# A change to a kernel

A Trainium2 kernel in Tile. Each change is traced through the code before it is run; then its result is given, and at the end why.

## The inputs

From the reference program:

~~~python
kernel_name = 'mk_sandwich_d1_jaxref_r8_07be8e'
~~~

The reference program's inputs, by name, type and shape:

~~~text
L0_attn_hidden_states: float32 [8, 512, 128]
L0_attn_Wq: float32 [256, 128]
L0_attn_Wk: float32 [256, 128]
L0_attn_Wv: float32 [1024, 128]
L0_attn_Wo: float32 [128, 1024]
L0_attn_g_weight: float32 [64]
L0_ffn_Wqkv: float32 [6, 128, 3072]
L0_ffn_q_scale: float32 [6, 64]
L0_ffn_k_scale: float32 [6, 64]
L0_ffn_Wo: float32 [6, 1024, 128]
L0_ffn_ln_g: float32 [6, 128]
L0_ffn_ln_b: float32 [6, 128]
L0_ffn_W1: float32 [6, 128, 682]
L0_ffn_b1: float32 [6, 682]
L0_ffn_W2: float32 [6, 341, 128]
L0_ffn_b2: float32 [6, 128]
~~~

## The kernel

This version passes the check below. Lines that stand in the diff are not repeated here, as marked.

~~~python
from contextlib import ExitStack
import concourse.bass as bass
import concourse.tile as tile
from concourse import mybir
from concourse._compat import with_exitstack
from concourse.masks import make_identity
F32 = mybir.dt.float32
BF16 = mybir.dt.bfloat16
AF = mybir.ActivationFunctionType
ALU = mybir.AluOpType
AX = mybir.AxisListType
PSUM = bass.MemoryType.PSUM
P = 128
DM = 128
H = 16
FD = 16
HD = 64
W = 32
NEG = -(2.0**100)
EPS = 1e-5
@with_exitstack
def sandwich_kernel(ctx: ExitStack, tc: tile.TileContext, ins: dict, out: bass.AP):
    nc = tc.nc
    x_d = ins["L0_attn_hidden_states"]
    B, N, _ = x_d.shape
    NB = N // P
    assert B >= 2
    DEPTH = ins["L0_ffn_Wqkv"].shape[0]
    INNER = H * HD
    DI = ins["L0_ffn_W2"].shape[1]
    CH = [(c, min(P, DI - c)) for c in range(0, DI, P)]
    NCH = len(CH)
    const = ctx.enter_context(tc.tile_pool(name="const", bufs=1))
    ident = const.tile([P, P], F32, tag="ident", name="ident")
    make_identity(nc, ident)
    identb = const.tile([P, P], BF16, tag="identb", name="identb")
    nc.vector.tensor_copy(identb, ident)
    eps = const.tile([P, 1], F32, tag="eps", name="eps")
    nc.vector.memset(eps, EPS)
    dram = ctx.enter_context(tc.tile_pool(name="dram", bufs=1, space=bass.MemoryType.DRAM))
    x1 = [dram.tile([P, NB, DM], F32, tag=f"x1_{b}", name=f"x1_{b}") for b in range(B)]
# ... lines 42 to 51 stand in the diff
        nc.tensor.transpose(ps[:cols, :rows], src, ident[:rows, :rows])
    tables, exps, divisions = [], [], []
    def log_and_exp(behind):
        ld = nc.scalar.preload_act_table_set("natural_log_exp_and_others")
        if behind is not None:
            issue_behind(ld, behind)
        tables.append(ld)
    def gelu_only():
        ld = nc.scalar.preload_act_table_set("gelu_and_others")
        issue_behind(ld, exps[-1])
        tables.append(ld)
    def issue_behind(later, earlier):
        tc.add_manual_dep(
            later.ins, earlier.ins.name,
            mybir.DependencyInfo(mybir.DependencyClass.NoSync, mybir.DependencyReason.DATA),
            reason="order on an engine",
        )
    def inverse_root(dst, src, bias=0.0):
        ln = nc.scalar.activation(dst, src, AF.Ln, bias=bias)
        issue_behind(ln, tables[-1])
        exps.append(nc.scalar.activation(dst, dst, AF.Exp, scale=-0.5))
    def layer_norm(pool, dst, src, nb, by_log=False):
        st = pool.tile([P, nb, 6], F32, tag="ln_st", name="ln_st")
        mv = pool.tile([P, nb, 2], F32, tag="ln_mv", name="ln_mv")
        rs = pool.tile([P, nb], F32, tag="ln_rs", name="ln_rs")
        for j in range(nb):
            nc.vector.bn_stats(st[:, j, :], src[:, j, :])
        for j in range(nb):
            nc.vector.bn_aggr(mv[:, j, :], st[:, j, :])
        if by_log:
            inverse_root(rs, mv[:, :, 1], eps)
        else:
            nc.vector.tensor_scalar(rs, mv[:, :, 1], EPS, None, ALU.add)
            nc.scalar.activation(rs, rs, AF.Sqrt)
            nc.vector.reciprocal(rs, rs)
        for j in range(nb):
# ... lines 88 to 339 stand in the diff
            wqkv, ins["L0_ffn_Wqkv"][l].rearrange("p (t s c) -> p t s c", t=3, s=2)
        )
        wo = wl.tile([P, NP, DM], F32, tag="wo", name=f"wo_{l}")
        nc.sync.dma_start(wo, ins["L0_ffn_Wo"][l].rearrange("(c p) d -> p c d", p=P))
        w1 = wl.tile([P, 2 * DI], F32, tag="w1", name=f"w1_{l}")
        nc.sync.dma_start(w1, ins["L0_ffn_W1"][l])
        w2 = wl.tile([P, NCH, DM], F32, tag="w2", name=f"w2_{l}")
        for c, (c0, cn) in enumerate(CH):
            nc.sync.dma_start(w2[:cn, c, :], ins["L0_ffn_W2"][l, c0 : c0 + cn, :])
        tab = wl.tile([P, 4, NB, HD], F32, tag="tab", name=f"tab_{l}")
        for s in range(2):
            sc = qks[:, s, l, :]
            nc.gpsimd.tensor_tensor(
                tab[:, 2 * s], rot[:, 2 * s], sc.unsqueeze(1).to_broadcast([P, NB, HD]), ALU.mult
            )
            for a, o in ((0, HF), (HF, 0)):
                nc.gpsimd.tensor_tensor(
                    tab[:, 2 * s + 1, :, a : a + HF],
                    rot[:, 2 * s + 1, :, a : a + HF],
                    sc[:, o : o + HF].unsqueeze(1).to_broadcast([P, NB, HF]),
                    ALU.mult,
                )
        return dict(wqkv=wqkv, wo=wo, w1=w1, w2=w2, tab=tab)
    def proj(u, s):
        L, b, j = u["L"], u["b"], u["j"]
        wqkv, tab = L["wqkv"], L["tab"]
        lhs = state[b][:, j * P : (j + 1) * P]
        if s == 0:
            u["ss"] = f2.tile([P, 2, H], F32, tag="ss", name="ss")
            u["qk"] = f2.tile([P, 2, H, 2, HF], F32, tag="qk", name="qk")
        ss, qk = u["ss"], u["qk"]
        ps = psum.tile([P, 2, H, HF], F32, tag="mm", name="mm")
        for a in range(2):
            nc.tensor.matmul(
                ps[:, a].rearrange("p h d -> p (h d)"), lhs, wqkv[:, s, a, :], start=True, stop=True
            )
        sq = f2.tile([P, H, 2, HF], F32, tag="sq", name="sq")
        t1 = f2.tile([P, 2, H, HF], F32, tag="t1", name="t1")
        t2 = f2.tile([P, 2, H, HF], F32, tag="t2", name="t2")
        def turned(a):
            nc.vector.tensor_tensor(
                t2[:, a], ps[:, 1 - a],
                tab[:, 2 * s + 1, j, HF * a : HF * (a + 1)].unsqueeze(1).to_broadcast([P, H, HF]),
                ALU.mult,
            )
        def straight():
            nc.vector.tensor_tensor(
                t1, ps,
                tab[:, 2 * s, j, :].rearrange("p (a d) -> p a d", a=2).unsqueeze(2)
                .to_broadcast([P, 2, H, HF]),
                ALU.mult,
            )
        def squared(a):
            nc.scalar.activation(sq[:, :, a, :], ps[:, a], AF.Square)
        turned(0)
        turned(1)
        straight()
        squared(0)
        squared(1)
        u["sq"] = sq
        if s == 0:
            sum_squares(u, 0)
        nc.gpsimd.tensor_tensor(qk[:, s].rearrange("p h a d -> p a h d"), t1, t2, ALU.add)
    def sum_squares(u, s):
        su = nc.vector.tensor_reduce(
            u["ss"][:, s], u["sq"].rearrange("p h a d -> p h (a d)"), AX.X, ALU.add
        )
        if s == 1 and divisions:
            issue_behind(su, divisions[-1])
    def unit_length(u):
        ss, qk = u["ss"], u["qk"]
        inverse_root(ss, ss)
        nc.gpsimd.tensor_scalar(ss, ss, 1e12, None, ALU.min)
        for i in range(2):
            t = qk[:, i].rearrange("p h a d -> p h (a d)")
            nc.gpsimd.tensor_tensor(
                t, t, ss[:, i, :].unsqueeze(2).to_broadcast([P, H, HD]), ALU.mult
            )
    def values(u):
        L, b, j = u["L"], u["b"], u["j"]
        lhs = state[b][:, j * P : (j + 1) * P]
        v0 = f3.tile([P, 2, 512], F32, tag="v0", name="v0")
        ps = psum.tile([P, 2, 512], F32, tag="mm", name="mm")
        for p in range(2):
            nc.tensor.matmul(ps[:, p, :], lhs, L["wqkv"][:, 2, p, :], start=True, stop=True)
        nc.scalar.copy(v0, ps)
        v2 = f2.tile([P, 4, 512], F32, tag="v2", name="v2")
        for p in range(2):
            if j == 0:
                nc.gpsimd.memset(v2[HD * p : HD * p + W, 0, :], 0.0)
            else:
                nc.sync.dma_start(v2[HD * p : HD * p + W, 0, :], u["B"]["v0"][P - W : P, p, :])
            nc.sync.dma_start(v2[HD * p + W : HD * (p + 1), 0, :], v0[0:W, p, :])
            for w in range(1, 4):
                nc.sync.dma_start(
                    v2[HD * p : HD * (p + 1), w, :], v0[W * (w - 1) : W * (w + 1), p, :]
                )
        u["B"]["v0"] = v0
        u["v2"] = v2
    def by_features(u, c):
        j, qk, B_ = u["j"], u["qk"], u["B"]
        if c == 0:
            u["qT"] = f1.tile([P, NP, P], F32, tag="qT", name="qT")
            if j == 0:
                B_["kT"] = f2.tile([P, NP, W + P], F32, tag="kT", name="kT")
                nc.gpsimd.memset(B_["kT"][:, :, :W], 0.0)
            u["kT"] = B_["kT"]
        for s in range(2):
            ps = psum.tile([P, 4, P], F32, tag="tr", name="tr")
            for i in range(4):
                h0 = 2 * (c + i)
                transposed(ps[:, i, :], qk[:, s, h0 : h0 + 2].rearrange("p h a d -> p (h a d)"), P, P)
            dst = u["qT"][:, c : c + 4, :] if s == 0 else u["kT"][:, c : c + 4, W:]
            with tc.high_priority():
                nc.scalar.copy(dst, ps)
        if c == NP - 4 and j < NB - 1:
            B_["kT"] = f2.tile([P, NP, W + P], F32, tag="kT", name="kT")
            nc.gpsimd.tensor_copy(B_["kT"][:, :, :W], u["kT"][:, :, P:])
    def scores(u):
        qT, kT = u["qT"], u["kT"]
        mk = mask0 if u["j"] == 0 else mask
        sp = psum.tile([P, 2, NP, 2 * W], F32, tag="s", name="sp", bufs=1)
        for p in range(2):
            nc.tensor.matmul(
                sp[:, p], identb, mk.unsqueeze(1).to_broadcast([P, NP, 2 * W]),
                start=True, stop=False, skip_group_check=True,
            )
        for pair in range(NP):
            for w in range(4):
                for p in range(2):
                    nc.tensor.matmul(
                        sp[W * w : W * (w + 1), p, pair, :],
                        qT[HD * p : HD * (p + 1), pair, W * w : W * (w + 1)],
                        kT[HD * p : HD * (p + 1), pair, W * w : W * (w + 2)],
                        start=False, stop=True, skip_group_check=True,
                    )
        mx = f2.tile([P, 2, NP], F32, tag="mx", name="mx")
        with tc.high_priority():
            nc.vector.tensor_reduce(mx, sp, AX.X, ALU.max, negate=True)
        pe = f2.tile([P, NP, 2, 2 * W], F32, tag="pe", name="pe")
        for pair in range(NP):
            for p in range(2):
                ex = nc.scalar.activation(
                    pe[:, pair, p, :], sp[:, p, pair, :], AF.Exp, bias=mx[:, p, pair : pair + 1]
                )
                issue_behind(ex, tables[-1])
        exps.append(ex)
        su = f2.tile([P, NP, 2], F32, tag="su", name="su")
        nc.vector.tensor_reduce(su, pe, AX.X, ALU.add)
        nc.vector.reciprocal(su, su)
        u["pe"], u["su"] = pe, su
    def by_keys(u):
        pe = u["pe"]
        u["pT"] = pT = f1.tile([P, NP, P], F32, tag="pT", name="pT")
        for c in range(0, NP, 4):
            ps = psum.tile([P, 4, P], F32, tag="tr", name="tr")
            for i in range(4):
                transposed(ps[:, i, :], pe[:, c + i].rearrange("p a k -> p (a k)"), P, P)
            with tc.high_priority():
                nc.scalar.copy(pT[:, c : c + 4, :], ps)
    def weigh_values(u):
        v2, pT, su = u["v2"], u["pT"], u["su"]
        po = psum.tile([P, 2, NP, HD], F32, tag="s", name="po", bufs=1)
        for pair in range(NP):
            for w in range(4):
                for p in range(2):
                    r = slice(HD * p, HD * (p + 1))
                    nc.tensor.matmul(
                        po[W * w : W * (w + 1), p, pair, :],
                        pT[r, pair, W * w : W * (w + 1)],
                        v2[r, w, HD * pair : HD * (pair + 1)],
                        start=True, stop=True,
                    )
        u["on"] = on = f1.tile([P, NP, 2, HD], F32, tag="on", name="on")
        with tc.high_priority():
            dv = nc.vector.tensor_tensor(
                on.rearrange("t c p d -> t p c d"), po,
                su.rearrange("t c p -> t p c").unsqueeze(3).to_broadcast([P, 2, NP, HD]), ALU.mult,
            )
        divisions.append(dv)
    def out_by_features(u):
        on = u["on"]
        u["oT"] = oT = f1.tile([P, NP, P], F32, tag="oT", name="oT")
        for c in range(0, NP, 4):
            ps = psum.tile([P, 4, P], F32, tag="tr", name="tr")
            for i in range(4):
                transposed(ps[:, i, :], on[:, c + i].rearrange("p a d -> p (a d)"), P, P)
            with tc.high_priority():
                nc.scalar.copy(oT[:, c : c + 4, :], ps)
    def out_project(u):
        L, b, j, oT = u["L"], u["b"], u["j"], u["oT"]
        py = psum.tile([P, P], F32, tag="tr", name="py")
        for c in range(NP):
            nc.tensor.matmul(py, L["wo"][:, c, :], oT[:, c, :], start=(c == 0), stop=(c == NP - 1))
        for a in range(2):
            r = slice(HD * a, HD * (a + 1))
            sl = state[b][r, j * P + a : (j + 1) * P + a]
            with tc.high_priority():
                nc.vector.tensor_tensor(sl, py[r], sl, ALU.add)
    def feed_norm(u):
        b = u["b"]
        ps = psum.tile([P, NB, P], F32, tag="mm", name="nx")
        for j in range(NB):
            transposed(ps[:, j, :], state[b][:, j * P : (j + 1) * P], P, P)
        u["xn"] = xn = f1.tile([P, NB, DM], F32, tag="xn", name="xn")
        layer_norm(f2, xn, ps, NB, by_log=True)
    def feed_hidden(u, c):
        L, l, xnT, gT = u["L"], u["l"], u["xnT"], u["gT"]
        w1 = L["w1"]
        c0, cn = CH[c]
        pg = psum.tile([P, 2, N], F32, tag="mm", name="mm")
        nc.tensor.matmul(pg[:cn, 0], w1[:, DI + c0 : DI + c0 + cn], xnT, start=True, stop=True)
        nc.tensor.matmul(pg[:cn, 1], w1[:, c0 : c0 + cn], xnT, start=True, stop=True)
        ge = f2.tile([P, N], F32, tag="ge", name="ge")
        gelu = nc.scalar.activation(ge[:cn], pg[:cn, 0], AF.Gelu, bias=b1_c[:cn, NCH + c, l : l + 1])
        with tc.high_priority():
            nc.vector.scalar_tensor_tensor(
                gT[:cn, c, :], pg[:cn, 1], b1_c[:cn, c, l : l + 1], ge[:cn], ALU.add, ALU.mult
            )
        issue_behind(gelu, tables[-1])
        if c == NCH - 1:
            log_and_exp(gelu)
    def feed_first(u):
        l, xn = u["l"], u["xn"]
        ps = psum.tile([P, NB, P], F32, tag="tr", name="tr")
        for j in range(NB):
            transposed(ps[:, j, :], xn[:, j, :], P, P)
        u["xnT"] = xnT = f1.tile([P, N], F32, tag="xnT", name="xnT")
        with tc.high_priority():
            nc.vector.tensor_scalar(
                xnT, ps.rearrange("p a b -> p (a b)"), g_c[:, l : l + 1], b_c[:, l : l + 1], ALU.mult, ALU.add
            )
    def feed_middle(u):
        u["gT"] = f1.tile([P, NCH, N], F32, tag="gT", name="gT")
        for c in range(NCH):
            feed_hidden(u, c)
    def feed_last(u):
        L, l, b, gT = u["L"], u["l"], u["b"], u["gT"]
        py = psum.tile([P, N], F32, tag="mm", name="py")
        for c, (c0, cn) in enumerate(CH):
            nc.tensor.matmul(
                py, L["w2"][:cn, c, :], gT[:cn, c, :], start=(c == 0), stop=(c == NCH - 1)
            )
        last = l == DEPTH - 1
        if last:
            fs = f1.tile([P, N], F32, tag="xnT", name="fs")
        for a in range(2):
            r = slice(HD * a, HD * (a + 1))
            sl = state[b][r, a : N + a]
            nc.vector.scalar_tensor_tensor(
                fs[r] if last else sl, py[r], b2_c[r, l : l + 1], sl, ALU.add, ALU.add
            )
        if last:
            ps = psum.tile([P, NB, P], F32, tag="tr", name="tr")
            for j in range(NB):
                transposed(ps[:, j, :], fs[:, j * P : (j + 1) * P], P, P)
            fo = f1.tile([P, NB, DM], F32, tag="xn", name="fo")
            layer_norm(f2, fo, ps, NB, by_log=True)
            xr = f1.tile([P, NB, DM], F32, tag="xr", name="xr")
            nc.sync.dma_start(xr, x1[b])
            nc.gpsimd.tensor_tensor(fo, fo, xr, ALU.add)
            nc.sync.dma_start(out[b].rearrange("(n p) d -> p n d", p=P), fo)
    log_and_exp(None)
    units = []
    for l in range(DEPTH):
        for b in range(B):
            whole = {}
            units += [dict(l=l, b=b, j=j, B=whole) for j in range(NB)]
    layers = {}
# ... lines 609 to 615 stand in the diff
                if u["l"] not in layers:
                    layers[u["l"]] = load_layer(u["l"])
                u["L"] = layers[u["l"]]
            gelus = 0 <= t - 5 < len(units) and units[t - 5]["j"] == NB - 1
            if gelus:
                gelu_only()
            at(t, 0, proj, 0)
            at(t, 3, out_project)
            at(t, 0, proj, 1)
            at(t, 2, by_keys)
            at(t, 0, values)
            at(t, 1, by_features, 0)
            at(t, 2, weigh_values)
            at(t, 0, sum_squares, 1)
            if not gelus:
                at(t, 0, unit_length)
            at(t, 1, by_features, 4)
            at(t, 3, feed_norm, ends=True)
            at(t, 4, feed_first, ends=True)
            at(t, 5, feed_middle, ends=True)
            if gelus:
                at(t, 0, unit_length)
# ... lines 638 to 643 stand in the diff
    half = np.arange(0, HD, 2, dtype=f)
    inv_freq = f(1.0) / f(10000.0) ** (half / f(HD))
    t = np.arange(n, dtype=f)
    ang = t[:, None] * inv_freq[None, :]
    base = (half + f(0.4 * HD)) / f(1.4 * HD)
    power = (t - f(n // 2)) / f(W // 2)
    scale = base[None, :] ** power[:, None]
    scale = np.concatenate([scale, scale], -1)
    cos = np.concatenate([np.cos(ang), np.cos(ang)], -1)
# ... lines 653 to 658 stand in the diff
    "L0_ffn_W1", "L0_ffn_b1", "L0_ffn_W2", "L0_ffn_b2",
]
def kernel(**inputs):
    import numpy as np
    import concourse.bacc as bacc
    from concourse.bass_utils import run_bass_kernel_spmd
    nc = bacc.Bacc("TRN2", target_bir_lowering=False, num_devices=1)
    given = {name: np.ascontiguousarray(inputs[name]) for name in _INS}
    w = given["L0_ffn_Wqkv"]
    d, m, _ = w.shape
    w = w.reshape(d, m, 3, H * HD)
    wq = w[:, :, :2].reshape(d, m, 2, H, 2, HD // 2).transpose(0, 1, 2, 4, 3, 5).reshape(d, m, 2, H * HD)
# ... lines 671 to 676 stand in the diff
        aps[name] = nc.dram_tensor(
            f"in_{name}_dram", a.shape, mybir.dt.from_np(a.dtype), kind="ExternalInput"
        ).ap()
    shape = given["L0_attn_hidden_states"].shape
    out = nc.dram_tensor("out_0_dram", shape, F32, kind="ExternalOutput").ap()
    with tile.TileContext(nc) as tc:
        sandwich_kernel(tc, aps, out)
    r = run_bass_kernel_spmd(nc, [arrays], core_ids=[0])
    return r.results[0]["out_0_dram"]
~~~

## The check

Each version is built for the chip and then run in the instruction-level simulator with its race detector on. The run must end, and the outputs must be finite and agree with the reference within bounds. A version can fail by a data race, a semaphore race, a deadlock, NaN or inf, wrong values, a read of memory that it has not written, or a refusal by the build. The simulator fills memory that was never written with NaN and refuses most reads of bytes that still belong to an earlier tile. Tile gives a tile its slot at its first write; tiles of one tag take their slots in the order in which the code first writes them, while other ready work may be reordered; a deadlock over slots is found when the kernel is built. The race detector takes semaphore waits and drains, with what follows from them, as order. Queue order serves between TensorE's matmuls and transposes, except in the row-tile case below; on another engine it does not order a compute instruction's write after an earlier compute instruction's read, whatever the distance. It also counts as data races, when nothing orders them, two engines on one PSUM bank and 32-partition quadrant, reads included; two matmuls from different row tiles of one tiling mode into one bank and quadrant; and two Pool instructions in which different Q7 cores both read or both write the same 16 partitions, the cores being counted from each operand's start partition. A wait on an engine's compute instruction covers its earlier compute instructions. Most reads of SBUF or PSUM bytes last written under another tensor's name are refused, padding included.

## Change 1, to the kernel above

~~~diff
--- before.py
+++ after.py
@@ -42,10 +42,11 @@
     state = [const.tile([P, N + 1], F32, tag=f"state_{b}", name=f"state_{b}") for b in range(B)]
     for b in range(B):
         nc.vector.memset(state[b][HD:P, 0:1], 0.0)
-    g_c = const.tile([P, DEPTH], F32, tag="g_c", name="g_c")
-    b_c = const.tile([P, DEPTH], F32, tag="b_c", name="b_c")
-    b2_c = const.tile([P, DEPTH], F32, tag="b2_c", name="b2_c")
-    b1_c = const.tile([P, 2 * NCH, DEPTH], F32, tag="b1_c", name="b1_c")
+    NV = 3 * DEPTH + 2 * NCH * DEPTH
+    vec = const.tile([P, NV + 1], F32, tag="vec", name="vec")
+    g_c, b_c, b2_c = (vec[:, i * DEPTH : (i + 1) * DEPTH] for i in range(3))
+    b1_c = vec[:, 3 * DEPTH : NV].rearrange("p (c l) -> p c l", l=DEPTH)
+    gw = vec[:, NV : NV + 1]
     mask = const.tile([P, 2 * W], BF16, tag="mask", name="mask")
     mask0 = const.tile([P, 2 * W], BF16, tag="mask0", name="mask0")
     def transposed(ps, src, rows, cols):
@@ -88,252 +89,227 @@
             nc.vector.tensor_scalar(
                 dst[:, j, :], src[:, j, :], mv[:, j, 0:1], rs[:, j : j + 1], ALU.subtract, ALU.mult
             )
-    with tc.tile_pool(name="w1st", bufs=1) as wp, tc.tile_pool(name="a2", bufs=2) as a2, tc.tile_pool(
-        name="a3", bufs=3
-    ) as a3, tc.tile_pool(name="psum1", bufs=2, space=PSUM) as psum:
-        xin = {}
-        def load_x(b):
-            xin[b] = a3.tile([P, NB, DM], F32, tag="xin", name=f"xin_{b}")
-            nc.sync.dma_start(xin[b], x_d[b].rearrange("(n p) d -> p n d", p=P))
-        w_nat = {}
-        for nm in ("Wq", "Wk", "Wv"):
-            w_d = ins[f"L0_attn_{nm}"]
-            w_nat[nm] = wp.tile([P, w_d.shape[0] // P, DM], F32, tag=f"nat_{nm}", name=f"nat_{nm}")
-            eng = nc.scalar if nm == "Wv" else nc.sync
-            eng.dma_start(w_nat[nm], w_d.rearrange("(c p) d -> p c d", p=P))
-            if nm == "Wq":
-                load_x(0)
-        wo_nat = wp.tile([DM, INNER], F32, tag="nat_Wo", name="nat_Wo")
-        nc.scalar.dma_start(wo_nat, ins["L0_attn_Wo"])
-        gw = wp.tile([P, 1], F32, tag="gw", name="gw")
-        g_d = ins["L0_attn_g_weight"].rearrange("(d o) -> d o", o=1)
-        nc.scalar.dma_start(gw[0:HD], g_d)
-        nc.scalar.dma_start(gw[HD:P], g_d)
-        rows = {}
-        for nm in ("ln_g", "ln_b", "b2", "b1"):
-            w_d = ins[f"L0_ffn_{nm}"]
-            rows[nm] = wp.tile([DEPTH, w_d.shape[1]], F32, tag=f"row_{nm}", name=f"row_{nm}")
-            nc.scalar.dma_start(rows[nm], w_d)
-        tri_w = wp.tile([P, NB, P], F32, tag="tri_w", name="tri_w")
-        nc.gpsimd.memset(tri_w, 1.0)
-        nc.gpsimd.affine_select(
-            out=tri_w[:, 0, :], in_=tri_w[:, 0, :], compare_op=ALU.is_ge, fill=0.0,
-            base=0, pattern=[[1, P]], channel_multiplier=-1,
-        )
-        tri_f = tri_w.rearrange("p a b -> p (a b)")
-        tri = wp.tile([P, 2, P], F32, tag="tri", name="tri")
-        nc.gpsimd.memset(tri, 0.0)
-        nc.gpsimd.affine_select(
-            out=tri[:, 0, :], in_=tri[:, 0, :], compare_op=ALU.is_ge, fill=NEG,
-            base=0, pattern=[[1, P]], channel_multiplier=-1,
-        )
-        nc.gpsimd.affine_select(
-            out=tri[:, 1, :], in_=tri[:, 1, :], compare_op=ALU.is_ge, fill=NEG,
-            base=0, pattern=[[-1, P]], channel_multiplier=1,
-        )
-        for qd in range(4):
-            r = slice(qd * W, (qd + 1) * W)
-            nc.vector.tensor_copy(mask[r].rearrange("p (s j) -> p s j", s=2), tri[r, :, r])
-        nc.vector.tensor_copy(mask0, mask)
-        nc.vector.memset(mask0[0:W, 0:W], NEG)
-        wqk = {}
-        for nm in ("Wq", "Wk"):
-            wqk[nm] = wp.tile([P, H, 2 * FD], F32, tag=f"T_{nm}", name=f"T_{nm}")
-            nc.gpsimd.memset(wqk[nm], 0.0)
-            for c in range(H * FD // P):
-                ps = psum.tile([P, P], F32, tag="tr", name="tr")
-                transposed(ps, w_nat[nm][:, c, :], P, P)
-                nc.vector.tensor_copy(
-                    wqk[nm][:, c * 8 : (c + 1) * 8, 0:FD], ps.rearrange("p (h d) -> p h d", d=FD)
-                )
-        wvT = wp.tile([P, INNER], F32, tag="wvT", name="wvT")
-        woT = wp.tile([P, H // 2, DM], F32, tag="woT", name="woT")
-        for c in range(0, INNER // P, 4):
-            ps = psum.tile([P, 4, P], F32, tag="tr", name="tr")
-            for j in range(4):
-                transposed(ps[:, j, :], w_nat["Wv"][:, c + j, :], P, P)
-            nc.scalar.copy(wvT[:, c * P : (c + 4) * P], ps.rearrange("p a b -> p (a b)"))
-            ps = psum.tile([P, 4, P], F32, tag="tr", name="tr")
-            for j in range(4):
-                transposed(ps[:, j, :], wo_nat[:, (c + j) * P : (c + j + 1) * P], P, P)
-            nc.scalar.copy(woT[:, c : c + 4, :], ps)
-        for nm, dst in (("ln_g", g_c), ("ln_b", b_c), ("b2", b2_c)):
-            ps = psum.tile([P, P], F32, tag="tr", name="tr")
-            transposed(ps, rows[nm], DEPTH, DM)
-            nc.vector.tensor_copy(dst, ps[:, :DEPTH])
-        for s in range(2):
-            for c, (c0, cn) in enumerate(CH):
-                ps = psum.tile([P, P], F32, tag="tr", name="tr")
-                transposed(ps, rows["b1"][:, s * DI + c0 : s * DI + c0 + cn], DEPTH, cn)
-                nc.vector.tensor_copy(b1_c[:cn, s * NCH + c, :], ps[:cn, :DEPTH])
-        def front(b):
-            u = {}
-            if b + 1 < B:
-                load_x(b + 1)
-            u["x"] = x = xin.pop(b)
-            xl = a2.tile([P, NB, DM], F32, tag="xl", name=f"xl_{b}")
-            layer_norm(a2, xl, x, NB)
-            ps = psum.tile([P, NB, P], F32, tag="tr", name="tr")
-            for j in range(NB):
-                transposed(ps[:, j, :], xl[:, j, :], P, P)
-            xlT = a2.tile([P, N], F32, tag="xlT", name=f"xlT_{b}")
-            nc.vector.tensor_copy(xlT, ps.rearrange("p a b -> p (a b)"))
-            ps = psum.tile([P, N], F32, tag="tr", name="cs")
-            for m in range(NB):
-                nc.tensor.matmul(
-                    ps[:, m * P :], xl[:, m, :], tri_f[:, : N - m * P], start=(m == 0), stop=(m == NB - 1)
-                )
-            u["cum"] = cum = a2.tile([P, N], F32, tag="cum", name=f"cum_{b}")
-            nc.vector.tensor_copy(cum, ps)
-            u["qk"] = qk = {}
-            for nm in ("Wq", "Wk"):
-                qk[nm] = a2.tile([P, H // 4, N], F32, tag=f"t{nm}", name=f"t{nm}_{b}")
-                for g in range(H // 4):
-                    ps = psum.tile([P, N], F32, tag="tr", name="mm")
-                    nc.tensor.matmul(
-                        ps, wqk[nm][:, 4 * g : 4 * g + 4, :].rearrange("p h d -> p (h d)"), xlT,
-                        start=True, stop=True,
-                    )
-                    nc.scalar.copy(qk[nm][:, g, :], ps)
-            u["v"] = v = [a2.tile([P, INNER], F32, tag=f"v{j}", name=f"v{j}_{b}") for j in range(NB)]
-            for j in range(NB):
-                for s in range(0, INNER, 512):
-                    ps = psum.tile([P, 512], F32, tag="tr", name="mm")
-                    nc.tensor.matmul(
-                        ps, xlT[:, j * P : (j + 1) * P], wvT[:, s : s + 512], start=True, stop=True
-                    )
-                    nc.vector.tensor_copy(v[j][:, s : s + 512], ps)
-            return u
-        steps = [(pair, m) for pair in range(H // 2) for m in range(NB)]
-        def scores(u, pair, m):
-            n = N - m * P
-            sc = psum.tile([P, 2, N], F32, tag="s", name="sc")
-            for i in range(2):
-                h = 2 * pair + i
-                r = slice(32 * (h % 4), 32 * (h % 4) + 32)
-                nc.tensor.matmul(
-                    sc[:, i, :n],
-                    u["qk"]["Wk"][r, h // 4, m * P : (m + 1) * P],
-                    u["qk"]["Wq"][r, h // 4, m * P :],
-                    start=True, stop=True,
-                )
-            am = a3.tile([P, 2, N], F32, tag="am", name="am")
-            nc.scalar.activation(am[:, :, :n], sc[:, :, :n], AF.Square, bias=1.0, scale=0.25)
-            nc.gpsimd.tensor_tensor(
-                am[:, :, :P], am[:, :, :P], tri_w[:, 0:1, :].to_broadcast([P, 2, P]), ALU.mult
-            )
-            u["am", pair, m] = am
-        def weigh(u, pair, m):
-            if m == 0:
-                u["y", pair] = y = psum.tile([P, N], F32, tag="y", name="y")
-                nc.tensor.matmul(
-                    y, wvT[:, pair * P : (pair + 1) * P], u["cum"], start=True, stop=False,
-                    skip_group_check=True,
-                )
-            y, am = u["y", pair], u.pop(("am", pair, m))
-            n = N - m * P
-            for i in range(2):
-                h = 2 * pair + i
-                nc.tensor.matmul(
-                    y[HD * i : HD * (i + 1), m * P :],
-                    u["v"][m][:, h * HD : (h + 1) * HD],
-                    am[:, i, :n],
-                    start=False, stop=(m == NB - 1), skip_group_check=True,
-                )
-            if m == NB - 1:
-                yT = a2.tile([P, N], F32, tag="yT", name="yT", bufs=3)
-                nc.vector.tensor_copy(yT, u.pop(("y", pair)))
-                u["yT", pair] = yT
-        def head_norm(u, pair):
-            yT = u.pop(("yT", pair))
-            y = psum.tile([P, NB, 2, HD], F32, tag="tr", name="yt")
-            for j in range(NB):
-                transposed(y[:, j].rearrange("p h d -> p (h d)"), yT[:, j * P : (j + 1) * P], P, P)
-            ysq = a2.tile([P, NB * 2, HD], F32, tag="ysq", name="ysq")
-            yf = y.rearrange("p n h d -> p (n h) d")
-            nc.scalar.activation(ysq, yf, AF.Square)
-            ss = a2.tile([P, NB * 2], F32, tag="yss", name="yss")
-            nc.vector.tensor_reduce(ss, ysq, AX.X, ALU.add)
-            nc.vector.tensor_scalar(ss, ss, 1.0 / HD, 4.0 * EPS, ALU.mult, ALU.add)
-            nc.scalar.activation(ss, ss, AF.Sqrt)
-            nc.vector.reciprocal(ss, ss)
-            yn = a2.tile([P, NB, P], F32, tag="yn", name="yn")
-            nc.vector.tensor_tensor(
-                yn.rearrange("p n (h d) -> p (n h) d", h=2), yf,
-                ss.unsqueeze(2).to_broadcast([P, NB * 2, HD]), ALU.mult,
-            )
-            u["yn", pair] = yn
-        def head_back(u, pair):
-            yn = u.pop(("yn", pair))
-            ps = psum.tile([P, NB, P], F32, tag="tr", name="tr")
-            for j in range(NB):
-                transposed(ps[:, j, :], yn[:, j, :], P, P)
-            if pair == 0:
-                u["ynT"] = a2.tile([P, H // 2, N], F32, tag="ynT", name="ynT", bufs=1)
-            nc.scalar.activation(
-                u["ynT"][:, pair, :], ps.rearrange("p a b -> p (a b)"), AF.Copy, scale=gw
-            )
-        def back(b, u):
-            po = psum.tile([P, NB, DM], F32, tag="tr", name="po")
-            for nb in range(NB):
-                for c in range(H // 2):
-                    nc.tensor.matmul(
-                        po[:, nb, :], u["ynT"][:, c, nb * P : (nb + 1) * P], woT[:, c, :],
-                        start=(c == 0), stop=(c == H // 2 - 1),
-                    )
-            ao = a2.tile([P, NB, DM], F32, tag="ao", name="ao")
-            layer_norm(a2, ao, po, NB)
-            xr = a2.tile([P, NB, DM], F32, tag="xr", name="xr")
-            nc.gpsimd.tensor_tensor(xr, u["x"], ao, ALU.add)
-            nc.sync.dma_start(x1[b], xr)
-            xs = a2.tile([P, NB, DM], F32, tag="xs", name="xs")
-            layer_norm(a2, xs, xr, NB)
-            ps = psum.tile([P, NB, P], F32, tag="tr", name="tr")
-            for j in range(NB):
-                transposed(ps[:, j, :], xs[:, j, :], P, P)
-            pf = ps.rearrange("p a b -> p (a b)")
-            for a in range(2):
-                r = slice(HD * a, HD * (a + 1))
-                nc.vector.tensor_copy(state[b][r, a : N + a], pf[r])
-        nxt = front(0)
-        prev = None
-        for b in range(B):
-            u = nxt
-            for k in range(len(steps) + 2):
-                if k < len(steps):
-                    scores(u, *steps[k])
-                if k >= 2:
-                    pair, m = steps[k - 2]
-                    weigh(u, pair, m)
-                    if m == 0 and pair >= 2:
-                        head_back(u, pair - 2)
-                    if m == 1 and pair >= 1:
-                        head_norm(u, pair - 1)
-                if k == 6 and prev is not None:
-                    back(b - 1, prev)
-                if k == 16 and b + 1 < B:
-                    nxt = front(b + 1)
-            head_back(u, H // 2 - 2)
-            head_norm(u, H // 2 - 1)
-            head_back(u, H // 2 - 1)
-            prev = u
-        back(B - 1, prev)
-    psum = ctx.enter_context(tc.tile_pool(name="psum2", bufs=2, space=PSUM))
+    psum = ctx.enter_context(tc.tile_pool(name="psum", bufs=2, space=PSUM))
     wl = ctx.enter_context(tc.tile_pool(name="wl", bufs=2))
-    c2 = ctx.enter_context(tc.tile_pool(name="c2", bufs=1))
     f2 = ctx.enter_context(tc.tile_pool(name="f2", bufs=2))
     f3 = ctx.enter_context(tc.tile_pool(name="f3", bufs=3))
     f1 = ctx.enter_context(tc.tile_pool(name="f1", bufs=1))
-    rot = c2.tile([P, 4, NB, HD], F32, tag="rot", name="rot")
+    HF = HD // 2
+    NP = H // 2
+    NQ = H // 4
+    xin = {}
+    def load_x(b):
+        t = f2.tile([P, NP, W + P], F32, tag="kT", name=f"xin_{b}")
+        xin[b] = t.rearrange("p a b -> p (a b)")[:, : NB * DM].rearrange("p (n d) -> p n d", d=DM)
+        nc.sync.dma_start(xin[b], x_d[b].rearrange("(n p) d -> p n d", p=P))
+    tw = wl.tile([P, 3, 2, 512], F32, tag="wqkv", name="tw")
+    a_w = ins["attn_w"].rearrange("p (t s c) -> p t s c", t=3, s=2)
+    nc.sync.dma_start(tw[:, 0], a_w[:, 0])
+    load_x(0)
+    nc.sync.dma_start(tw[:, 1], a_w[:, 1])
+    nc.sync.dma_start(tw[:, 2], a_w[:, 2])
+    nc.sync.dma_start(vec, ins["vectors"])
+    wqk = tw[:, 0]
+    wvT = tw[:, 1].rearrange("p s c -> p (s c)")
+    woT = tw[:, 2].rearrange("p s (c d) -> p (s c) d", d=DM)
+    keep = const.tile([P, P], F32, tag="keep", name="keep")
+    nc.gpsimd.memset(keep, 1.0)
+    nc.gpsimd.affine_select(
+        out=keep, in_=keep, compare_op=ALU.is_ge, fill=0.0, base=0, pattern=[[1, P]], channel_multiplier=-1,
+    )
+    same = const.tile([P, P], F32, tag="same", name="same")
+    nc.vector.memset(same, 0.0)
+    for a in range(2):
+        nc.vector.memset(same[HD * a : HD * (a + 1), HD * a : HD * (a + 1)], 1.0)
+    eps4 = const.tile([P, 1], F32, tag="eps4", name="eps4")
+    nc.vector.memset(eps4, 4.0 * EPS)
+    t = f3.tile([P, 2, 512], F32, tag="v0", name="tri")
+    tri = t.rearrange("p a b -> p (a b)")[:, : 2 * P].rearrange("p (a b) -> p a b", b=P)
+    nc.gpsimd.memset(tri, 0.0)
+    nc.gpsimd.affine_select(
+        out=tri[:, 0, :], in_=tri[:, 0, :], compare_op=ALU.is_ge, fill=NEG,
+        base=0, pattern=[[1, P]], channel_multiplier=-1,
+    )
+    nc.gpsimd.affine_select(
+        out=tri[:, 1, :], in_=tri[:, 1, :], compare_op=ALU.is_ge, fill=NEG,
+        base=0, pattern=[[-1, P]], channel_multiplier=1,
+    )
+    for qd in range(4):
+        r = slice(qd * W, (qd + 1) * W)
+        nc.vector.tensor_copy(mask[r].rearrange("p (s j) -> p s j", s=2), tri[r, :, r])
+    nc.vector.tensor_copy(mask0, mask)
+    nc.vector.memset(mask0[0:W, 0:W], NEG)
+    NG = NQ * B
+    bt = [dict() for _ in range(B)]
+    gr = [dict() for _ in range(NG)]
+    def norm_in(b):
+        if b + 1 < B:
+            load_x(b + 1)
+        bt[b]["xl"] = xl = f1.tile([P, NB, DM], F32, tag="xn", name=f"xl_{b}")
+        layer_norm(f2, xl, xin.pop(b), NB, by_log=True)
+    def in_by_features(b):
+        xl = bt[b].pop("xl")
+        ps = psum.tile([P, NB, P], F32, tag="tr", name="tr")
+        for j in range(NB):
+            transposed(ps[:, j, :], xl[:, j, :], P, P)
+        bt[b]["xlT"] = xlT = f2.tile([P, N], F32, tag="ge", name=f"xlT_{b}")
+        nc.scalar.copy(xlT, ps.rearrange("p a b -> p (a b)"))
+        cb = f2.tile([P, NB], F32, tag="cb", name=f"cb_{b}")
+        nc.vector.memset(cb[:, 0:1], 0.0)
+        nc.vector.tensor_reduce(cb[:, 1:NB], ps[:, : NB - 1, :], AX.X, ALU.add)
+        for j in range(2, NB):
+            nc.vector.tensor_tensor(cb[:, j : j + 1], cb[:, j : j + 1], cb[:, j - 1 : j], ALU.add)
+        bt[b]["cb"] = cb
+    def sums_before(b):
+        ps = psum.tile([P, NP, NB], F32, tag="tr", name="vs")
+        for c in range(NP):
+            nc.tensor.matmul(ps[:, c, :], wvT[:, c * P : (c + 1) * P], bt[b]["cb"], start=True, stop=True)
+        bt[b]["vs"] = vs = f2.tile([P, NP, NB], F32, tag="vs", name=f"vs_{b}")
+        nc.vector.tensor_copy(vs, ps)
+    def project_qk(G):
+        b, g = divmod(G, NQ)
+        gr[G]["qk"] = qk = f2.tile([P, 2, N], F32, tag="pe", name=f"tqk_{G}")
+        for s in range(2):
+            ps = psum.tile([P, N], F32, tag="tr", name="qk")
+            nc.tensor.matmul(ps, wqk[:, s, g * P : (g + 1) * P], bt[b]["xlT"], start=True, stop=True)
+            nc.scalar.copy(qk[:, s], ps)
+    def project_v(G):
+        b, g = divmod(G, NQ)
+        gr[G]["v"] = v = f3.tile([P, NB, 4 * HD], F32, tag="v0", name=f"tv_{G}")
+        for j0 in range(0, NB, 2):
+            ps = psum.tile([P, 2, 4 * HD], F32, tag="tr", name="vv")
+            for j in range(2):
+                nc.tensor.matmul(
+                    ps[:, j], bt[b]["xlT"][:, (j0 + j) * P : (j0 + j + 1) * P],
+                    wvT[:, g * 4 * HD : (g + 1) * 4 * HD], start=True, stop=True,
+                )
+            nc.vector.tensor_copy(v[:, j0 : j0 + 2], ps)
+    STEPS = [[0], [1], [2, 3]]
+    steps = [(G, s) for G in range(NG) for s in range(len(STEPS))]
+    def squares(k):
+        G, s = steps[k]
+        qk = gr[G]["qk"]
+        sc = [psum.tile([P, 2, N], F32, tag="mm", name="sc") for _ in range(2)]
+        at_, places = 0, []
+        for m in STEPS[s]:
+            n = N - m * P
+            for h in range(4):
+                r = slice(32 * h, 32 * h + 32)
+                nc.tensor.matmul(
+                    sc[h // 2][:, h % 2, at_ : at_ + n],
+                    qk[r, 1, m * P : (m + 1) * P], qk[r, 0, m * P :], start=True, stop=True,
+                    skip_group_check=True,
+                )
+            places.append((m, at_, n))
+            at_ += n
+        am = f2.tile([P, 4, 512], F32, tag=("qk", "v2")[k % 2], name="am")
+        for i in range(2):
+            nc.scalar.activation(
+                am[:, 2 * i : 2 * i + 2, :at_], sc[i][:, :, :at_], AF.Square, bias=1.0, scale=0.25
+            )
+        for m, o, n in places:
+            nc.vector.scalar_tensor_tensor(
+                am[:, :, o : o + P], am[:, :, o : o + P], 1.0,
+                keep.unsqueeze(1).to_broadcast([P, 4, P]), ALU.add, ALU.mult,
+            )
+        gr[G]["am", s] = am, places
+    def weigh(k):
+        G, s = steps[k]
+        b, g = divmod(G, NQ)
+        if s == 0:
+            gr[G]["y"] = psum.tile([P, 2, N], F32, tag="s", name="y", bufs=1)
+        y, v = gr[G]["y"], gr[G]["v"]
+        am, places = gr[G].pop(("am", s))
+        for m, o, n in places:
+            for h in range(4):
+                r = slice(HD * (h % 2), HD * (h % 2 + 1))
+                nc.tensor.matmul(
+                    y[r, h // 2, m * P :], v[:, m, h * HD : (h + 1) * HD], am[:, h, o : o + n],
+                    start=(m == 0), stop=(m == NB - 1), skip_group_check=True,
+                )
+        if s == len(STEPS) - 1:
+            yT = f2.tile([P, 2, NB, P], F32, tag="sq", name="yT")
+            with tc.high_priority():
+                for i in range(2):
+                    nc.vector.tensor_tensor(
+                        yT[:, i], y[:, i].rearrange("p (n m) -> p n m", m=P),
+                        bt[b]["vs"][:, 2 * g + i, :].unsqueeze(2).to_broadcast([P, NB, P]), ALU.add,
+                    )
+            ysq = f2.tile([P, 2, N], F32, tag="t1", name="ysq")
+            nc.scalar.activation(ysq, yT.rearrange("p a n m -> p a (n m)"), AF.Square)
+            gr[G]["yT"], gr[G]["ysq"] = yT, ysq
+    def head_norm(G):
+        yT, ysq = gr[G].pop("yT"), gr[G].pop("ysq")
+        rs = f2.tile([P, 2, N], F32, tag="t2", name="rs")
+        for i in range(2):
+            ps = psum.tile([P, N], F32, tag="tr", name="ms")
+            nc.tensor.matmul(ps, same, ysq[:, i], start=True, stop=True)
+            ln = nc.scalar.activation(rs[:, i], ps, AF.Ln, bias=eps4, scale=1.0 / HD)
+            issue_behind(ln, tables[-1])
+        exps.append(nc.scalar.activation(rs, rs, AF.Exp, scale=-0.5))
+        gr[G]["yn"] = yn = f1.tile([P, 2, N], F32, tag=("qT", "pT", "on", "oT")[G % NQ], name="yn")
+        nc.vector.scalar_tensor_tensor(
+            yn.rearrange("p a n -> p (a n)"), yT.rearrange("p a n m -> p (a n m)"), gw,
+            rs.rearrange("p a n -> p (a n)"), ALU.mult, ALU.mult,
+        )
+    def attn_out(b):
+        po = psum.tile([P, NB, DM], F32, tag="tr", name="po")
+        for nb in range(NB):
+            for c in range(NP):
+                nc.tensor.matmul(
+                    po[:, nb, :], gr[NQ * b + c // 2]["yn"][:, c % 2, nb * P : (nb + 1) * P], woT[:, c, :],
+                    start=(c == 0), stop=(c == NP - 1),
+                )
+        xr = f1.tile([P, NB, DM], F32, tag="xr", name="xr")
+        nc.sync.dma_start(xr, x_d[b].rearrange("(n p) d -> p n d", p=P))
+        t = f1.tile([P, NCH, N], F32, tag="gT", name="ao")
+        ao = t[:, 0].rearrange("p (n d) -> p n d", d=DM)
+        layer_norm(f2, ao, po, NB, by_log=True)
+        nc.gpsimd.tensor_tensor(xr, xr, ao, ALU.add)
+        nc.sync.dma_start(x1[b], xr)
+        t = f1.tile([P, N], F32, tag="xnT", name="xs")
+        bt[b]["xs"] = xs = t.rearrange("p (n d) -> p n d", d=DM)
+        layer_norm(f2, xs, xr, NB, by_log=True)
+    def to_state(b):
+        xs = bt[b].pop("xs")
+        ps = psum.tile([P, NB, P], F32, tag="tr", name="tr")
+        for j in range(NB):
+            transposed(ps[:, j, :], xs[:, j, :], P, P)
+        pf = ps.rearrange("p a b -> p (a b)")
+        for a in range(2):
+            r = slice(HD * a, HD * (a + 1))
+            nc.vector.tensor_copy(state[b][r, a : N + a], pf[r])
+    def slot(k):
+        G, ph = divmod(k, len(STEPS))
+        b, g = divmod(G, NQ)
+        if k < len(steps):
+            squares(k)
+        if ph == 0 and 0 <= G - 2 < NG:
+            head_norm(G - 2)
+        if ph == 1 and G + 1 < NG:
+            project_qk(G + 1)
+        if ph == 2 and G + 1 < NG:
+            project_v(G + 1)
+        if g == 0 and ph == 1 and b + 1 < B:
+            norm_in(b + 1)
+        if g == 1 and ph == 0 and b + 1 < B:
+            in_by_features(b + 1)
+        if g == 1 and ph == 1 and b + 1 < B:
+            sums_before(b + 1)
+        if g == 1 and ph == 2 and b >= 1 and k < len(steps):
+            attn_out(b - 1)
+        if g == 2 and ph == 2 and b >= 1 and k < len(steps):
+            to_state(b - 1)
+        if 0 <= k - 2 < len(steps):
+            weigh(k - 2)
+    rot = const.tile([P, 4, NB, HD], F32, tag="rot", name="rot")
     nc.sync.dma_start(rot, ins["rotary"].rearrange("k (n p) d -> p k n d", p=P))
-    qks = c2.tile([P, 2, DEPTH, HD], F32, tag="qks", name="qks")
+    qks = const.tile([P, 2, DEPTH, HD], F32, tag="qks", name="qks")
     for s, nm in enumerate(("q_scale", "k_scale")):
         nc.sync.dma_start(
             qks[:, s].rearrange("p l d -> p (l d)"),
             ins[f"L0_ffn_{nm}"].rearrange("l d -> (l d)").partition_broadcast(P),
         )
-    HF = HD // 2
-    NP = H // 2
     def load_layer(l):
         wqkv = wl.tile([P, 3, 2, 512], F32, tag="wqkv", name=f"wqkv_{l}")
         nc.sync.dma_start(
@@ -609,7 +585,16 @@
     def at(t, lag, step, *args, ends=False):
         if 0 <= t - lag < len(units) and (not ends or units[t - lag]["j"] == NB - 1):
             step(units[t - lag], *args)
+    rest = {0: lambda: head_norm(NG - 1), 1: lambda: attn_out(B - 1), 3: lambda: to_state(B - 1)}
     with tc.manual_schedule(engines={mybir.EngineType.PE}):
+        norm_in(0)
+        in_by_features(0)
+        project_qk(0)
+        project_v(0)
+        sums_before(0)
+        layers[0] = load_layer(0)
+        for k in range(len(steps) + 2):
+            slot(k)
         for t in range(len(units) + 7):
             if t < len(units):
                 u = units[t]
@@ -638,6 +623,8 @@
             at(t, 6, feed_last, ends=True)
             at(t, 1, scores)
             at(t, 2, out_by_features)
+            if t in rest:
+                rest[t]()
 def _rotary(n):
     import numpy as np
     f = np.float32
@@ -653,6 +640,28 @@
     sin = np.concatenate([-np.sin(ang), np.sin(ang)], -1)
     inv = f(1.0) / scale
     return np.stack([f(8.0) * cos * scale, f(8.0) * sin * scale, cos * inv, sin * inv]).astype(f)
+def _vectors(given):
+    import numpy as np
+    cols = [given[f"L0_ffn_{nm}"].T for nm in ("ln_g", "ln_b", "b2")]
+    b1 = given["L0_ffn_b1"]
+    di = b1.shape[1] // 2
+    for s in range(2):
+        for c in range(0, di, P):
+            n = min(P, di - c)
+            part = np.zeros((P, b1.shape[0]), np.float32)
+            part[:n] = b1[:, s * di + c : s * di + c + n].T
+            cols.append(part)
+    cols.append(np.tile(given["L0_attn_g_weight"], 2)[:, None])
+    return np.ascontiguousarray(np.concatenate(cols, 1))
+def _attn_weights(given):
+    import numpy as np
+    parts = []
+    for nm in ("Wq", "Wk"):
+        w = given[f"L0_attn_{nm}"].reshape(H, FD, DM)
+        parts.append(np.pad(w, ((0, 0), (0, FD), (0, 0))).reshape(2 * FD * H, DM).T)
+    parts.append(given["L0_attn_Wv"].T)
+    parts.append(given["L0_attn_Wo"].T.reshape(H // 2, P, DM).transpose(1, 0, 2).reshape(P, H // 2 * DM))
+    return np.ascontiguousarray(np.concatenate(parts, 1))
 _INS = [
     "L0_attn_hidden_states", "L0_attn_Wq", "L0_attn_Wk", "L0_attn_Wv", "L0_attn_Wo", "L0_attn_g_weight",
     "L0_ffn_Wqkv", "L0_ffn_q_scale", "L0_ffn_k_scale", "L0_ffn_Wo", "L0_ffn_ln_g", "L0_ffn_ln_b",
@@ -671,6 +680,11 @@
     wv = w[:, :, 2:].reshape(d, m, 1, H // 2, 2, HD).transpose(0, 1, 2, 4, 3, 5).reshape(d, m, 1, H * HD)
     given["L0_ffn_Wqkv"] = np.ascontiguousarray(np.concatenate([wq, wv], 2).reshape(d, m, 3 * H * HD))
     given["rotary"] = _rotary(given["L0_attn_hidden_states"].shape[1])
+    given["vectors"] = _vectors(given)
+    given["attn_w"] = _attn_weights(given)
+    for nm in ("attn_Wq", "attn_Wk", "attn_Wv", "attn_Wo", "attn_g_weight",
+               "ffn_ln_g", "ffn_ln_b", "ffn_b1", "ffn_b2"):
+        del given[f"L0_{nm}"]
     arrays, aps = {}, {}
     for name, a in given.items():
         arrays[f"in_{name}_dram"] = a
~~~

### Trace

**Step 1. The diff hunk by hunk.**
- Hunk 1: `g_c`, `b_c`, `b2_c`, `b1_c` and `gw` become views of one `vec` tile.
- Hunk 2: the whole first phase goes, with its pools. One `psum` pool (tags "mm", "tr", "s") serves both phases. The attention borrows the second phase's tags: "kT" for x, "wqkv" for `tw`, "v0" for `tri` and v, "pe" for q/k, "qk"/"v2" for `am`, "sq"/"t1"/"t2" for the head norm, "qT"/"pT"/"on"/"oT" for `yn`, and "xn", "xnT", "gT", "xr", "ge".
- Hunk 3: the attention runs inside `manual_schedule`, and its tail is placed by `rest`.
- Hunk 4: `if t in rest: rest[t]()` stands at the end of trip t.
- Hunks 5 and 6: the host packs `vectors` and `attn_w` and deletes nine inputs.

**Step 2. Packed vectors.** The columns are 3·DEPTH, then 2·NCH blocks of DEPTH, then one, which is NV+1. The block order s·NCH+c matches `b1_c[:cn, NCH + c, ...]`. `nc.sync.dma_start(vec, ins["vectors"])` writes all of it. The deleted names are no longer read by any printed line.

**Step 3. Packed weights.** Wq and Wk are each 16·32 = 512 columns, Wv is 1024 and Wo is 1024. That gives 3072 = 3·2·512. Padding puts head h at rows 32h, its last 16 rows zero. Wo's block c lies at columns 128c, as `woT[:, c, :]` reads it. The layouts agree.

**Step 4. PSUM space and groups.** NB is 4, because `STEPS` covers m = 0..3, so N is 512. "mm" takes 2 banks × 2, "tr" 1 × 2 and "s" 2 × 1, which is 8 banks. In `squares`, row tile h writes `sc[h // 2][:, h % 2]`, so each row tile has its own bank. For s=2 the same row tile writes columns 0..255 and then 256..383. The second start clears bits but not data, and nothing accumulates there. In `weigh`, heads 0 and 1 share bank 0 but use quadrants 0-1 and 2-3. Start at m=0 covers all 512 columns, and m=1..3 accumulate. The Trainium skill's page "PSUM — Partial Sum Buffer" gives the zero region as bank × written quadrants, so no group clears another.

**Step 5. Are the values still the same?** The old sum is Σ(1+am)·v over keys up to the query. The new diagonal block is `(am + 1) * keep`, and later blocks carry only `am`. Their missing ones come from `vs`. `cb[0]` is 0, `cb[1]` is the sum of block 0, `cb[2]` is block 1 plus `cb[1]`, and `cb[3]` is block 2 plus `cb[2]`. That is exactly the earlier blocks. `same` sums each 64-partition half, and Ln then Exp(-0.5) with 1/64 and 4·EPS replaces the square root. The formulas agree.

**Step 6. Operands and tables.** `scalar_tensor_tensor` in `squares` and `head_norm` has two SBUF inputs starting at partition 0. The y addition has one PSUM input. Pool touches only SBUF. `log_and_exp(None)` is called before the schedule block, so `tables[-1]` exists for `norm_in(0)`. SBUF grows little beyond the second phase, since the tags are shared.

**Step 7. Slots inside the attention.** The qk tile of group G is last read in slot 3G+2, and G+1's is written in slot 3G+1, so two "pe" slots serve. v(G) is last read in slot 3G+4, and at most two are live of three. `am(k)` is read in slot k+2, with two slots per tag. `vs(b)` is last read in slot 12b+13, and `vs(b+2)` is written in slot 12b+16. `xlT(b)` is last read in slot 12b+8 and replaced in slot 12b+15. `yn(4b)` is read by `attn_out(b)` in slot 12b+17, and `yn(4b+4)` comes in slot 12b+18. No cycle appears here for batches before the last.

**Step 8. The last batch.** The slots run to k = 12B+1. At k = 12B, `head_norm(NG-2)` runs, and `weigh(12B-1)` ends the loop. Left over are `head_norm(NG-1)` at the end of t=0, `attn_out(B-1)` at the end of t=1 and `to_state(B-1)` at the end of t=3. Which second-phase tiles want the borrowed slots meanwhile? At t=0, `proj` writes "sq" and "t1" while `yT` and `ysq` of NG-1 hold one slot each. The other slot serves both projections in turn, since `sum_squares(u, 0)` and the Pool addition free it. Trip 0 goes through.

**Step 9. Trip t=1 and tag "qT".** `f1` has bufs=1. NG-4 = 4(B-1) is a multiple of 4, so `yn(NG-4)` sits in "qT". Its last readers are the c=0 and c=1 matmuls of `attn_out(B-1)`. In trip 1, `at(t, 1, by_features, 0)` handles unit 0 and makes `u["qT"] = f1.tile(..., tag="qT")`. The first write is `nc.scalar.copy(dst, ps)`. It needs the slot, so it must come after `attn_out(B-1)`. `attn_out(B-1)` is called only by `rest[1]`, after every `at` of trip 1.

**Step 10. Can TensorE reach `attn_out` anyway?** PE is under `tc.manual_schedule`. Before `rest[1]`, `at(t, 1, scores)` issues matmuls that read `qT[HD * p : ...]`. They wait for the copy, the copy waits for the "qT" slot, and the slot waits for matmuls that stand later on PE. That closes a cycle.

Would reordering on PE break it? Tag "tr" has two slots. In trip 1 `by_features` takes four "tr" tiles: q(c=0), k(c=0), q(c=4), k(c=4). Both q tiles are emptied only by copies into the blocked "qT", so together they hold both slots. k(c=4) gets none. `po` of `attn_out` is also tagged "tr" and is first written after k(c=4) in code order. It cannot start either, so the cycle holds under both readings.

**Step 11. Remaining places.** "pT" is wanted at t=2, after `attn_out`, and so are "on" and "oT". "xnT" with `xs` is freed at t=3, and `feed_first` wants it at t=7. `tw` is freed at t=1, before layer 1 is needed at t=4B. The lines at the head of the t loop load a layer only when its first unit comes up. None of them can move `rest[1]` ahead of `by_features`.

**Step 12. Weighing.** The layouts, arithmetic, banks and operand rules hold as far as printed. The one fault is the "qT" slot in trip 1. It is independent of timing and of data, and it is met when the schedule is built, before any value is computed. The forecast is a deadlock over slots.

Verdict before the run: it deadlocks (chance of passing: 5 in 100).

### Result

The version deadlocked.

~~~text
DeadlockException: Deadlock detected!
Tile tab_2_21542 (needed by I-21543, InstTensorTensor from kernel.py::328) is waiting for a slot of tag 'tab' of pool 'wl' (bufs=2); all of that tag's slots are held by tab_0_218, tab_1_12461.
Tile wqkv_1_12451 (needed by I-12452, InstDMACopy from kernel.py::315) is waiting for a slot of tag 'wqkv' of pool 'wl' (bufs=2); all of that tag's slots are held by tw_111, wqkv_0_208.
Tile wo_2_21534 (needed by I-21535, InstDMACopy from kernel.py::319) is waiting for a slot of tag 'wo' of pool 'wl' (bufs=2); all of that tag's slots are held by wo_0_210, wo_1_12453.
Tile w1_2_21536 (needed by I-21537, InstDMACopy from kernel.py::321) is waiting for a slot of tag 'w1' of pool 'wl' (bufs=2); all of that tag's slots are held by w1_0_212, w1_1_12455.
Tile w2_2_21538 (needed by I-21539, InstDMACopy from kernel.py::324) is waiting for a slot of tag 'w2' of pool 'wl' (bufs=2); all of that tag's slots are held by w2_0_214, w2_1_12457.
Tile xr_51545 (needed by I-51546, InstDMACopy from kernel.py::575) is waiting for a slot of tag 'xr' (without tag= or offset=, a tile's tag is its name) of pool 'f1' (bufs=1); all of that tag's slots are held by xr_3973.
Tile qT_3816 (needed by I-3824, InstTensorCopy from kernel.py::430) is waiting for a slot of tag 'qT' (without tag= or offset=, a tile's tag is its name) of pool 'f1' (bufs=1); all of that tag's slots are held by yn_3548.
Tile tr_3843 (needed by I-3844, InstMatmult from kernel.py::53) is waiting for a slot of tag 'tr' (without tag= or offset=, a tile's tag is its name) of pool 'psum' (bufs=2); all of that tag's slots are held by tr_3819, tr_3837.
Tile v2_4058 (needed by I-4059, InstDMACopy from kernel.py::407) is waiting for a slot of tag 'v2' (without tag= or offset=, a tile's tag is its name) of pool 'f2' (bufs=2); all of that tag's slots are held by v2_3746, v2_3805.
If the tiles on a line above must be live at the same time, raise bufs= for their tag or give some of them another tag.
[cut]
~~~

## Trying a fix

Steps 9 and 10 found this fault. `qT_3816` waits for the slot held by `yn_3548`, and `tr_3843` waits behind `tr_3819` and `tr_3837`. The repair must issue `attn_out(B - 1)` before trip 1's `by_features`. It also releases `tw_111`, on which `wqkv_1_12451` waits.

~~~diff
--- before.py
+++ after.py
@@ -586,5 +586,5 @@
         if 0 <= t - lag < len(units) and (not ends or units[t - lag]["j"] == NB - 1):
             step(units[t - lag], *args)
-    rest = {0: lambda: head_norm(NG - 1), 1: lambda: attn_out(B - 1), 3: lambda: to_state(B - 1)}
+    rest = {0: lambda: (head_norm(NG - 1), attn_out(B - 1)), 3: lambda: to_state(B - 1)}
     with tc.manual_schedule(engines={mybir.EngineType.PE}):
         norm_in(0)
~~~

At the end of trip 0 all four `yn` tiles are written in code order and then read by `po`, so "qT", "pT", "on" and "oT" are free before trips 1 and 2. `po` takes a "tr" slot after the head norm's two short uses. `xs` holds "xnT" until trip 3, well before `feed_first`. No space is added. The remaining risk is a race or wrong value that the deadlock hid in this large rewrite. Chance of passing: 82 in 100.

The patched version passed the check.

The run confirms that closing both pieces of work in trip 0 breaks the cycle over slots, and that the values agree. The patched version was not run on a chip. The patch cures the fault and keeps the change's shared tags. It gives up the TensorE work of trip 1 that stood between `head_norm(NG - 1)` and `attn_out(B - 1)`. Issuing `attn_out(B - 1)` before trip 1's `by_features` is one repair and not the only one, as the "must" above has it: a second buffer for tag "qT" would likely serve too, at a cost in SBUF, not run.

## Why change 1 failed

The rule is that a new tile of a `bufs=1` tag gets its slot only after the last read of the tile before it, and that read must not itself wait for the new tile. It comes from the stated slot rule and the order of the calls. Before the change the attention had pools of its own, and `back(B - 1, prev)` stood ahead of the second phase.

On a chip. The build stops while the instructions are being ordered, so no program exists and nothing reaches a chip.

The trace in hindsight. The forecast was right, and by the real cause. Steps 9 and 10 decide the case and hold. Recounted, the slot numbers of step 7 hold: 12b+17 against 12b+18 for `yn`, and 12b+13 against 12b+16 for `vs`.

Step 11 left the omitted lines at the head of the t loop open, and they do not alter the cause. The patched version bears out the layouts and arithmetic of steps 2 to 6 within the check.

To carry over. When two phases share tags and the tail of one is interleaved with the other, list the last reader of each borrowed tile and check that nothing it waits for waits in turn for the new tile that takes the slot. Include the fixed order of its engine and the PSUM slots that this last reader itself needs. A last reader that stands in the code before the new tile's first write is the simple case; one that stands after it needs this check.
